# A change to a kernel

A Trainium2 kernel in raw Bass. Each change is traced through the code before it is run; then its result is given, and at the end why.

## The inputs

From the reference program:

~~~python
kernel_name = 'mk_lm_tower_d1_tok_ids256_r4_a9478b'
~~~

The reference program's inputs, by name, type and shape:

~~~text
x: int32 [128, 128]
L0_tok_emb_table: float32 [25001, 64]
L0_tok_geo_table: float32 [25001, 64]
L0_tok_visit_table: float32 [25001, 24]
L0_tok_w_item: float32 [64, 64]
L0_tok_b_item: float32 [64]
L0_tok_w_geo: float32 [64, 64]
L0_tok_b_geo: float32 [64]
L0_tok_w_visit: float32 [24, 64]
L0_tok_b_visit: float32 [64]
L0_tok_w_fuse: float32 [192, 64]
L0_tok_b_fuse: float32 [64]
L0_tok_ln_gamma: float32 [64]
L0_tok_ln_beta: float32 [64]
L0_attn_Wq: float32 [64, 64]
L0_attn_bq: float32 [64]
L0_attn_Wk: float32 [64, 64]
L0_attn_bk: float32 [64]
L0_attn_Wv: float32 [64, 64]
L0_attn_bv: float32 [64]
L0_attn_Wo: float32 [64, 64]
L0_attn_bo: float32 [64]
L0_ffn_attention_mask: float32 [8, 1, 1, 1024]
L0_ffn_wr: float32 [64, 1]
L0_ffn_br: float32 [1]
L0_ffn_w1: float32 [64, 256]
L0_ffn_b1: float32 [256]
L0_ffn_w2: float32 [256, 64]
L0_ffn_b2: float32 [64]
~~~

## The kernel

This version passes the check below. Parts that the changes do not touch are left out, as marked.

~~~python
from contextlib import ExitStack
import concourse.bass as bass
from concourse import mybir
F32 = mybir.dt.float32
F32R = mybir.dt.float32r
BF16 = mybir.dt.bfloat16
I32 = mybir.dt.int32
ALU = mybir.AluOpType
ACT = mybir.ActivationFunctionType
AX = mybir.AxisListType.X
P = 128
D = 64
VD = 24
FEAT = 2 * D + VD
HEADS = 4
HD = D // HEADS
VC = 32
HID = 4 * D
GB = 4
NG = P // GB
GT = GB * P
ROW = P // HEADS
KEEP = P // 2 - 1
LN_EPS = 1e-5
SCALE = HD ** -0.5
LOWEST = -3.0e38
FIRST = 4
TAIL = P - GB * 4
PARTS = ((0, TAIL), (TAIL, P))
DVE_SUMS = ((0, 16), (16, 8), (24, 8), (32, 8), (40, 8), (48, 8), (TAIL, 8), (P - GB, GB))
POOL_SUMS = ((56, 8), (64, 8), (72, 8), (80, 8), (88, 8), (96, 8), (104, 8), (TAIL + 8, 4))
ACT_SCALES = (1, 2, 3)
STORES = "PPPDDPPPPDDDDPDD"
_COLS = [
    ("w_q", P), ("w_k", P), ("w_v", P), ("w_1", HID),
    ("w_ig", P), ("w_vi", 2 * P), ("w_f", D), ("w_fv", P), ("w_2", 2 * D),
# ... lines 37 to 44 left out
PACKED = _at
def build(nc, ids, table, turned, packed, out):
    with ExitStack() as ctx:
        def sb(name, shape, dt=F32):
            return ctx.enter_context(nc.sbuf_tensor(name, shape, dt))
        def sem(name):
            return ctx.enter_context(nc.semaphore(name))
# ... lines 52 to 55 left out
        ident = w["ident"]
        ident_bf = sb("ident_bf", [P, P], BF16)
        ones = sb("ones", [P, P])
# ... lines 59 to 63 left out
        R = sb("R", [P, P, D])
        Y = sb("Y", [P, P, D])
        W = sb("W", [P, P])
        idx = [sb(f"idx{p}", [P, GB], I32) for p in range(2)]
        G = [sb(f"G{p}", [P, GB + 1, FEAT]) for p in range(2)]
# ... lines 69 to 90 left out
        V = [sb(f"V{p}", [P, GB, HEADS, VC]) for p in range(2)]
# ... lines 92 to 98 left out
        c3 = sb("c3", [P, GB, D])
# ... lines 100 to 104 left out
        wt_rank = sb("wt_rank", [P, P])
        left = sb("left", [P, P])
        top = sb("top", [P, 8])
        over = sb("over", [P, P])
        equal = sb("equal", [P, P])
        order = sb("order", [P, P])
        room = sb("room", [P, 1])
        coef_t = sb("coef_t", [P, P])
        coef = sb("coef", [P, P])
        psum = ctx.enter_context(nc.psum_tensor("psum", [P, 8, 512], F32))
        bank = [psum[:, n, :] for n in range(8)]
# ... lines 116 to 121 left out
        S = {n: sem(n) for n in (
# ... lines 123 to 135 left out
        )}
        wT_ready, vector_step, coefT_ready, cT_ready, coef_ready = (
            sem(n) for n in ("wT_ready", "vector_step", "coefT_ready", "cT_ready", "coef_ready"))
        scaled, summed, pool_scaled, pool_summed = (
            sem(n) for n in ("scaled", "summed", "pool_scaled", "pool_summed"))
        act_scaled = sem("act_scaled")
        stored = sem("stored")
        passed = sem("passed")
        def wait(eng, name, per, g, k=None, alone=False):
            k = per if k is None else k
            if type(g) is int:
                if g < 0:
                    return
                if g >= NG:
                    g, k = NG - 1, per
            eng.wait_ge(S[name], g * per + k)
            if alone and type(g) is not int:
                eng.sem_inc(passed, 1)
        def ends(eng, name, per, g, k=None, alone=False):
            if type(g) is int:
                wait(eng, name, per, g, k, alone)
        def on(g):
            return type(g) is not int or 0 <= g < NG
        def of(tile, g):
            return tile[:, bass.ds(g * GB, GB)]
        def pipeline(eng, step, ahead=2):
            turns = (NG - ahead - FIRST) // 2
            for i in range(-2, FIRST):
                step(i, i % 2, i // 2)
            with eng.Fori(0, turns) as t:
                for odd in range(2):
                    step(t * 2 + (FIRST + odd), odd, t + FIRST // 2)
            for i in range(FIRST + 2 * turns, NG - 2):
                step(i, i % 2, i // 2)
        def late(i):
            return type(i) is int and i >= NG
        def filling(i):
            return type(i) is int and i < 0
        def ffn_bank(d):
            return 1 if late(d + 1) else 6
        Q_BANKS, K_BANKS = (3, 4), (1, 2)
        def two_banks(banks, part=0):
            first, last = banks
            return psum[:, first:last + 1, part * 2 * P:(part + 1) * 2 * P]
        def by_row(tile):
            return tile.rearrange("p (r n) -> p r n", r=2)
# ... lines 182 to 195 left out
        def _(sp):
            sp.dma_start(ids_sb[:, :], ids).then_inc(ids_in, 16)
            sp.dma_start(wt[:, :], packed).then_inc(consts_in, 16)
            sp.wait_ge(zeros_ready, 3)
            def step(i, odd, half):
                c = i
                if on(c):
                    wait(sp, "max_t_ready", 1, c)
                    sp.dma_start(q_s[odd][HD:P:ROW, :].rearrange("h (b q) -> h b q", b=GB),
                                 max_t[:, :]).then_inc(S["max_row_in"], 16)
            pipeline(sp, step)
            step(NG - 2, 0, NG // 2 - 1)
            step(NG - 1, 1, NG // 2 - 1)
            def store(first, count):
                sp.dma_start(out[first:first + count, :, :].rearrange("b t d -> t b d"),
                             R[:, first:first + count, :]).then_inc(stored, 16)
            n_dve = n_pool = 0
            for who in STORES:
                if who == "D":
                    sp.wait_ge(summed, n_dve + 1)
                    store(*DVE_SUMS[n_dve])
                    n_dve += 1
                else:
                    sp.wait_ge(pool_summed, n_pool + 1)
                    store(*POOL_SUMS[n_pool])
                    n_pool += 1
            sp.wait_ge(stored, 16 * len(STORES))
        @block.gpsimd
        def _(pool):
            def fetch(g, par):
                wait(pool, "idx_ready", 1, g, alone=True)
                wait(pool, "gt_ready", 1, g - 2, alone=True)
                wait(pool, "gv_ready", 1, g - 2, alone=True)
                wait(pool, "u_ready", 1, g - 2, alone=True)
                for b in range(GB):
                    pool.indirect_dma_start(
                        G[par][:, b, :], None, turned if b >= 2 else table,
                        bass.IndirectOffsetOnAxis(ap=idx[par][:, b:b + 1], axis=0),
                    ).then_inc(gathered[par], 16)
            def rstd(ve, rs, src, dst, g):
                wait(pool, src, 1, g, alone=True)
                pool.tensor_tensor(rs[:, :], ve[:, :], minus_half[:, :], ALU.pow
                                   ).then_inc(S[dst], 1)
# ... lines 239 to 263 left out
            pool.wait_ge(consts_ready, 1)
            base(0, 0)
            def add_routed(n):
                first, count = POOL_SUMS[n]
                part = slice(first, first + count)
                pool.tensor_tensor(Y[:, part, :], Y[:, part, :],
                                   coef[:, part].unsqueeze(2).to_broadcast([P, count, D]),
                                   ALU.mult).then_inc(pool_scaled, 1)
                pool.wait_ge(pool_scaled, n + 1)
                pool.tensor_tensor(R[:, part, :], R[:, part, :], Y[:, part, :], ALU.add
                                   ).then_inc(pool_summed, 1)
            def weighted(d):
                wait(pool, "x3_ready", 1, d, alone=True)
                wait(pool, "w_ready", 1, d - 1, alone=True)
                pool.tensor_tensor(xw[:, :, :], x3[:, :, :],
                                   w["wr"].unsqueeze(1).to_broadcast([P, GB, D]), ALU.mult
                                   ).then_inc(S["xw_ready"], 1)
            def add_x3(d):
                wait(pool, "x3_ready", 1, d, alone=True)
                pool.tensor_tensor(of(R, d), of(R, d), x3[:, :, :], ALU.add
                                   ).then_inc(S["r_ready"], 1)
            def step(i, odd, half):
                a, d, nxt = i + 2, i - 2, i + 3
                if on(d):
                    rstd(ve3, rs3, "ve3_ready", "rs3_ready", d)
                if on(nxt):
                    fetch(nxt, 1 - odd)
                if on(a):
                    rstd(ve1, rs1, "ve1_ready", "rs1_ready", a)
                if on(nxt):
                    visit(nxt, 1 - odd, half + 1 + odd)
# ... lines 295 to 301 left out
                    rstd(ve2, rs2, "ve2_ready", "rs2_ready", a)
            pipeline(pool, step, ahead=3)
            rstd(ve3, rs3, "ve3_ready", "rs3_ready", NG - 4)
            weighted(NG - 4)
            add_x3(NG - 4)
            rstd(ve3, rs3, "ve3_ready", "rs3_ready", NG - 3)
            weighted(NG - 3)
            add_x3(NG - 3)
            pool.wait_ge(coef_ready, 1)
            wait(pool, "y_ready", 1, TAIL // GB - 1)
            add_routed(0)
            rstd(ve3, rs3, "ve3_ready", "rs3_ready", NG - 2)
            weighted(NG - 2)
            add_x3(NG - 2)
            add_routed(1)
            add_routed(2)
            rstd(ve3, rs3, "ve3_ready", "rs3_ready", NG - 1)
            weighted(NG - 1)
            add_x3(NG - 1)
            add_routed(3)
            add_routed(4)
            add_routed(5)
            add_routed(6)
            pool.wait_ge(coef_ready, 2)
            wait(pool, "y_ready", 1, NG - 2)
            add_routed(7)
        @block.scalar
        def _(act):
            def scale_routed(n):
                act.wait_ge(coef_ready, 1)
                wait(act, "y_ready", 1, TAIL // GB - 1)
                first, count = DVE_SUMS[n]
                for q in range(first, first + count):
                    last = act.activation(Y[:, q, :], Y[:, q, :], ACT.Copy, scale=coef[:, q:q + 1])
                last.then_inc(act_scaled, 1)
            act.wait_ge(consts_ready, 1)
            act.wait_ge(zeros_ready, 3)
            act.activation(table_for[0:1, 2:3], ident[0:1, 0:1], ACT.Gelu)
            def exponentials(c, h):
                ends(act, "pv_ready", 1, c - 1)
                wait(act, "st_ready", HEADS, c, h + 1)
                act.activation(prob[:, :, h, :], bank[h].rearrange("p (b q) -> p b q", b=GB),
                               ACT.Exp, scale=SCALE).then_inc(S["prob_ready"], 1)
            def hidden(d, m):
                ends(act, "f2_ready", 1, d - 1)
                wait(act, "f1_ready", 4, d)
                act.activation(by_row(hid[:, m, :]), two_banks((ffn_bank(d), ffn_bank(d) + 1), m),
                               ACT.Gelu_apprx_tanh, bias=w["b_1"][:, m:m + 1]
                               ).then_inc(S["hid_ready"], 1)
# ... lines 351 to 365 left out
            def values_out(e):
                wait(act, "pv_ready", 1, e)
                act.activation(pv_t[:, :], bank[5][:, :], ACT.Copy
                               ).then_inc(S["pvt_out"], 1)
# ... lines 370 to 378 left out
            def maxima_out(c):
                wait(act, "mt_ready", 1, c)
                ends(act, "max_row_in", 16, c - 1)
                act.activation(max_t[:, :], bank[0][0:GB * HEADS, 0:P], ACT.Copy
                               ).then_inc(S["max_t_ready"], 1)
            def x3_out(d):
                wait(act, "x3t_ready", 1, d)
                act.activation(x3t[:, :], bank[ffn_bank(d) + 1][:, 0:2 * P], ACT.Copy
                               ).then_inc(S["x3t_out"], 1)
            def load_for_ffn():
                act.activation(table_for[0:1, 0:1], ident[0:1, 0:1], ACT.Gelu_apprx_tanh)
            def queries_out(b, odd):
                wait(act, "q_ready", 2, b)
                ends(act, "st_ready", HEADS, b - 2)
                act.activation(by_row(q_s[1 - odd][:, :]), two_banks(Q_BANKS),
                               ACT.Identity, bias=w["b_q"]).then_inc(S["qs_ready"], 1)
            def load_for_exp():
                act.activation(table_for[0:1, 1:2], ident[0:1, 0:1], ACT.Exp)
# ... lines 397 to 442 left out
            queries_out(NG - 1, 0)
            hidden(NG - 4, 0)
            hidden(NG - 4, 1)
            exponentials(NG - 2, 2)
            exponentials(NG - 2, 3)
            exponentials(NG - 2, 0)
            exponentials(NG - 2, 1)
            x3_out(NG - 3)
            values_out(NG - 2)
            load_for_ffn()
            maxima_out(NG - 1)
            hidden(NG - 3, 0)
            hidden(NG - 3, 1)
            load_for_exp()
            exponentials(NG - 1, 0)
            exponentials(NG - 1, 1)
            exponentials(NG - 1, 2)
            exponentials(NG - 1, 3)
            values_out(NG - 1)
            x3_out(NG - 2)
            load_for_ffn()
            hidden(NG - 2, 0)
            hidden(NG - 2, 1)
            scale_routed(1)
            x3_out(NG - 1)
            scale_routed(2)
            hidden(NG - 1, 0)
            hidden(NG - 1, 1)
            scale_routed(3)
        @block.vector
        def _(dve):
            dve.wait_ge(ids_in, 16)
# ... lines 475 to 490 left out
            dve.wait_ge(vector_step, 2)
            dve.tensor_copy(wo_part[:, 1, :], wo_rest[:, 0, :]).then_inc(vector_step, 1)
            dve.wait_ge(vector_step, 3)
            dve.tensor_tensor(wo_rest[:, 1, :], wo_rest[:, 0, :], wo_part[:, 1, :], ALU.subtract
                              ).then_inc(vector_step, 1)
            dve.wait_ge(vector_step, 4)
            dve.tensor_copy(wo_part[:, 2, :], wo_rest[:, 1, :]).then_inc(consts_ready, 1)
            setup_steps = 4
            dve.wait_ge(consts_ready, 1)
            dve.wait_ge(zeros_ready, 3)
            def stats(src, st, done, g):
                for b in range(GB):
                    last = dve.bn_stats(st[:, b, :], src(b))
                last.then_inc(S[done], 1)
            def means(st, mv, st_done, mv_done, g):
                wait(dve, st_done, 1, g, alone=True)
                for b in range(GB):
                    last = dve.bn_aggr(mv[:, b, :], st[:, b, :])
                last.then_inc(S[mv_done], 1)
            def variances(mv, ve, mv_done, ve_done, g):
                wait(dve, mv_done, 1, g)
                dve.tensor_scalar(ve[:, :], mv[:, :, 1], LN_EPS, None, ALU.add
                                  ).then_inc(S[ve_done], 1)
            def over_features(column):
                return column.unsqueeze(2).to_broadcast([P, GB, D])
            def center(dst, src, mv, done, g):
                wait(dve, "mv" + done[1:], 1, g)
                dve.tensor_tensor(dst[:, :, :], src, over_features(mv[:, :, 0]), ALU.subtract
                                  ).then_inc(S[done], 1)
# ... lines 520 to 526 left out
            def done(ins):
                n[0] += 1
                ins.then_inc(vector_step, 1)
                dve.wait_ge(vector_step, n[0])
            def take_weights(part):
                rows = slice(0, PARTS[part][1] - PARTS[part][0])
                dve.wait_ge(wT_ready, part + 1)
                done(dve.tensor_scalar(wt_rank[rows, :], bank[4 * (1 - part)][rows, 0:P],
                                       w["br"][rows, :], None, ALU.add))
            def rounds(part, r0, r1):
                rows = slice(0, PARTS[part][1] - PARTS[part][0])
                for r in range(r0, r1):
                    src = left if r else wt_rank
                    done(dve.max(top[rows, :], src[rows, :]))
                    done(dve.match_replace(left[rows, :], top[rows, :], src[rows, :], LOWEST))
            def select(part):
                rows = slice(0, PARTS[part][1] - PARTS[part][0])
                done(dve.max(top[rows, :], left[rows, :]))
                done(dve.memset(top[rows, KEEP % 8:8], LOWEST))
                done(dve.match_replace(left[rows, :], top[rows, :], left[rows, :], LOWEST))
                dve.scalar_tensor_tensor(coef_t[rows, :], left[rows, :], LOWEST, wt_rank[rows, :],
                                         ALU.is_equal, ALU.mult).then_inc(coefT_ready, 1)
            def take_coef(part):
                dve.wait_ge(cT_ready, part + 1)
                first, end = PARTS[part]
                dve.tensor_copy(coef[:, first:end], bank[4][:, 0:end - first]
                                ).then_inc(coef_ready, 1)
                dve.wait_ge(coef_ready, part + 1)
            def add_routed(n):
                first, count = DVE_SUMS[n]
                part = slice(first, first + count)
                if n in ACT_SCALES:
                    dve.wait_ge(act_scaled, ACT_SCALES.index(n) + 1)
                else:
                    dve.tensor_tensor(Y[:, part, :], Y[:, part, :],
                                      coef[:, part].unsqueeze(2).to_broadcast([P, count, D]),
                                      ALU.mult).then_inc(scaled, 1)
                    dve.wait_ge(scaled, n + 1 - sum(m < n for m in ACT_SCALES))
                dve.tensor_tensor(R[:, part, :], R[:, part, :], Y[:, part, :], ALU.add
                                  ).then_inc(summed, 1)
            def ffn_out(d):
                wait(dve, "f2_ready", 1, d)
                dve.tensor_tensor(
                    of(Y, d), bank[ffn_bank(d) + 1][:, 0:GB * D].rearrange("p (b d) -> p b d", b=GB),
                    w["b2"].unsqueeze(1).to_broadcast([P, GB, D]), ALU.add
                ).then_inc(S["y_ready"], 1)
            def residual(d):
                wait(dve, "wo_ready", 1, d)
                dve.tensor_tensor(of(R, d), of(R, d),
                                  wo_bank(d)[:, 0:GB * D].rearrange("p (b d) -> p b d", b=GB),
                                  ALU.add).then_inc(S["h2_ready"], 1)
            def maxima(c, heads):
                for h in heads:
                    wait(dve, "s_ready", HEADS, c, h + 1)
                    dve.tensor_reduce(neg_max[:, GB * h:GB * h + GB],
                                      bank[h].rearrange("p (b k) -> p b k", b=GB),
                                      AX, ALU.max, negate=True).then_inc(S["max_ready"], 1)
# ... lines 584 to 592 left out
            def norm3(d):
                wait(dve, "rs3_ready", 1, d)
                ends(dve, "r_ready", 1, d - 1)
                ends(dve, "x3t_ready", 1, d - 1)
                wait(dve, "c3_ready", 1, d)
                scale(x3, c3, rs3, "x3_ready")
            def sums(e):
                wait(dve, "pb_ready", 1, e)
                dve.reciprocal(rsum[:, :, :], pv[:, :, :, HD]).then_inc(S["rsum_ready"], 1)
            def divide(e):
                wait(dve, "rsum_ready", 1, e)
                ends(dve, "ot_ready", 1, e - 1)
                dve.tensor_tensor(
                    o[:, :, 0:D].rearrange("p b (h d) -> p b h d", h=HEADS), pv[:, :, :, 0:HD],
                    rsum[:, :, :].unsqueeze(3).to_broadcast([P, GB, HEADS, HD]), ALU.mult
                ).then_inc(S["o_ready"], 1)
            def keys_out(b, odd):
                wait(dve, "k_ready", 2, b)
                ends(dve, "st_ready", HEADS, b - 2)
                dve.tensor_scalar(by_row(k_s[1 - odd][:, :]), two_banks(K_BANKS), w["b_k"],
                                  None, ALU.add).then_inc(S["ks_ready"], 1)
            def attention_out(e):
                wait(dve, "ot_ready", 1, e)
                dve.tensor_copy(o_t[:, :], bank[0][:, 0:2 * P].bitcast(BF16)
                                ).then_inc(S["o_t_ready"], 1)
# ... lines 618 to 622 left out
            def v_out(b, odd):
                wait(dve, "v_ready", 1, b)
                ends(dve, "pv_ready", 1, b - 2)
                dve.tensor_tensor(
                    V[1 - odd][:, :, :, 0:HD],
                    bank[4][:, 0:GB * D].rearrange("p (b h d) -> p b h d", b=GB, h=HEADS),
                    w["bv"].rearrange("p (h d) -> p h d", h=HEADS).unsqueeze(1).to_broadcast(
                        [P, GB, HEADS, HD]), ALU.add).then_inc(S["v_out"], 1)
# ... lines 631 to 643 left out
            def sums3(e):
                wait(dve, "h2_ready", 1, e, alone=True)
                stats(kept(e), st3, "st3_ready", e)
            def route(d):
                wait(dve, "xw_ready", 1, d)
                dve.tensor_reduce(of(W, d), xw[:, :, :], AX, ALU.add
                                  ).then_inc(S["w_ready"], 1)
            def step(i, odd, half):
# ... lines 652 to 663 left out
                    sums(e)
                if on(e):
                    divide(e)
                if on(b):
                    keys_out(b, odd)
                if on(e):
                    attention_out(e)
# ... lines 671 to 678 left out
                    center(c1, ft, mv1, "c1_ready", a)
                if on(a):
                    with_gamma(a)
                if on(b):
                    v_out(b, odd)
                if on(a):
                    masked(a)
# ... lines 686 to 713 left out
                    maxima(b, (3,))
                if on(d):
                    route(d)
            pipeline(dve, step, ahead=3)
            take_weights(0)
            center(c3, of(R, NG - 4), mv3, "c3_ready", NG - 4)
            norm2(NG - 1)
            norm3(NG - 4)
            maxima(NG - 2, (1,))
            sums(NG - 3)
            divide(NG - 3)
            keys_out(NG - 1, 0)
            attention_out(NG - 3)
            rounds(0, 0, 4)
            v_out(NG - 1, 0)
            residual(NG - 3)
            sums3(NG - 3)
            means(st3, mv3, "st3_ready", "mv3_ready", NG - 3)
            ffn_out(NG - 4)
            variances(mv3, ve3, "mv3_ready", "ve3_ready", NG - 3)
            center(c3, of(R, NG - 3), mv3, "c3_ready", NG - 3)
            route(NG - 4)
            rounds(0, 4, 6)
            norm3(NG - 3)
            maxima(NG - 1, (0, 1, 2, 3))
            sums(NG - 2)
            divide(NG - 2)
            attention_out(NG - 2)
            rounds(0, 6, KEEP // 8)
            select(0)
            residual(NG - 2)
            sums3(NG - 2)
            means(st3, mv3, "st3_ready", "mv3_ready", NG - 2)
            variances(mv3, ve3, "mv3_ready", "ve3_ready", NG - 2)
            center(c3, of(R, NG - 2), mv3, "c3_ready", NG - 2)
            ffn_out(NG - 3)
            route(NG - 3)
            take_coef(0)
            norm3(NG - 2)
            sums(NG - 1)
            divide(NG - 1)
            attention_out(NG - 1)
            route(NG - 2)
            residual(NG - 1)
            sums3(NG - 1)
            means(st3, mv3, "st3_ready", "mv3_ready", NG - 1)
            variances(mv3, ve3, "mv3_ready", "ve3_ready", NG - 1)
            center(c3, of(R, NG - 1), mv3, "c3_ready", NG - 1)
            wait(dve, "r_ready", 1, TAIL // GB - 1)
            add_routed(0)
            norm3(NG - 1)
            ffn_out(NG - 2)
            route(NG - 1)
            add_routed(1)
            take_weights(1)
            rounds(1, 0, KEEP // 8)
            select(1)
            ffn_out(NG - 1)
            add_routed(2)
            take_coef(1)
            add_routed(3)
            add_routed(4)
            add_routed(5)
            wait(dve, "r_ready", 1, NG - 1)
            add_routed(6)
            wait(dve, "y_ready", 1, NG - 1)
            add_routed(7)
        @block.tensor
        def _(pe):
            mm = nc.tensor.matmul
# ... lines 784 to 790 left out
            def attention_t(e):
                wait(pe, "o_ready", 1, e)
                wait(pe, "max_t_ready", 1, e + 1)
                for s in range(GB):
                    last = mm(bank[0][:, s * D:(s + 1) * D].bitcast(BF16),
                              o[:, s, :], ident_bf[:, :], start=True, stop=True,
                              is_transpose=True)
                last.then_inc(S["ot_ready"], 1)
            def project(e):
                wait(pe, "o_t_ready", 1, e)
                if late(e + 1):
                    ends(pe, "prob_ready", GB, e)
                else:
                    wait(pe, "hid_ready", 2, e - 1)
                for s in range(GB):
                    for n in range(3):
                        last = mm(wo_bank(e)[:, s * D:(s + 1) * D],
                                  o_t[0:D + 1, s * P:(s + 1) * P], wo_part[0:D + 1, n, :],
                                  start=(n == 0), stop=(n == 2))
                last.then_inc(S["wo_ready"], 1)
            def ffn_second(d):
                wait(pe, "hid_ready", 2, d)
                for s in range(GB):
                    for m in range(2):
                        last = mm(bank[ffn_bank(d) + 1][:, s * D:(s + 1) * D],
                                  hid[:, m, slot(s)[0]], w["w_2"][:, m * D:(m + 1) * D],
                                  start=(m == 0), stop=(m == 1))
                last.then_inc(S["f2_ready"], 1)
            def weights_t(part):
                first, end = PARTS[part]
                wait(pe, "w_ready", 1, end // GB - 1)
                wait(pe, "v_out", 1, NG - 2 + part)
                mm(bank[4 * (1 - part)][0:end - first, 0:P], W[:, first:end], ident,
                   start=True, stop=True, is_transpose=True).then_inc(wT_ready, 1)
            def coefficients(part):
                rows = slice(0, PARTS[part][1] - PARTS[part][0])
                pe.wait_ge(coefT_ready, part + 1)
                mm(bank[4][:, rows], coef_t[rows, :], ident[rows, rows],
                   start=True, stop=True, is_transpose=True).then_inc(cT_ready, 1)
            def values(odd):
                for s in range(GB):
# ... lines 832 to 836 left out
            def values_back(e):
                wait(pe, "pvt_out", 1, e)
                for s in range(GB):
                    last = mm(bank[5][:, s * P:(s + 1) * P], pv_t[:, s * P:(s + 1) * P], ident,
                              start=True, stop=True, is_transpose=True)
                last.then_inc(S["pb_ready"], 1)
# ... lines 843 to 862 left out
            def scores(c, odd):
                wait(pe, "ks_ready", 1, c)
                wait(pe, "qs_ready", 1, c)
                wait(pe, "prob_ready", HEADS, c - 1)
                for at in range(GB):
                    tok = slice(at * P, (at + 1) * P)
                    for h in range(HEADS):
                        rows = slice(ROW * h, ROW * h + ROW)
                        last = mm(bank[h][:, tok], q_s[odd][rows, tok], k_s[odd][rows, tok],
                                  start=True, stop=True, tile_position=(ROW * h, 0))
                        if at == GB - 1:
                            last.then_inc(S["s_ready"], 1)
# ... lines 875 to 893 left out
            def values_of(e, odd):
                ends(pe, "prob_ready", GB, e)
                ends(pe, "v_out", 1, e)
                wait(pe, "vt_out", 1, e + 3)
                values(odd)
# ... lines 899 to 915 left out
            def x3_t(d):
                wait(pe, "x3_ready", 1, d)
                ends(pe, "cat_ready", 1, d + 4)
                for j in range(2):
                    last = mm(bank[ffn_bank(d) + 1][:, j * P:(j + 1) * P],
                              x3[:, 2 * j:2 * j + 2, :].rearrange("p r d -> p (r d)"),
                              ident, start=True, stop=True, is_transpose=True)
                last.then_inc(S["x3t_ready"], 1)
            def maxima_t(c):
                wait(pe, "max_ready", GB, c)
                mm(bank[0][:, 0:P], neg_max[:, :], ident, start=True, stop=True,
                   is_transpose=True).then_inc(S["mt_ready"], 1)
# ... lines 928 to 949 left out
            def ffn_first(d):
                wait(pe, "x3t_out", 1, d)
                ends(pe, "fused_ready", 1, d + 4)
                for m in range(2):
                    for r in range(2):
                        rows = slice(r * D, r * D + D)
                        mm(bank[ffn_bank(d) + r][:, m * 2 * P:(m + 1) * 2 * P],
                           w["w_1"][rows, m * P:(m + 1) * P], x3t[rows, :],
                           start=True, stop=True, tile_position=(r * D, 0)
                           ).then_inc(S["f1_ready"], 1)
            def scores_back(c, odd):
                wait(pe, "max_row_in", 16, c)
                wait(pe, "o_t_ready", 1, c - 1)
                wait(pe, "qs_ready", 1, c + 1)
                wait(pe, "ks_ready", 1, c + 1)
                for at in range(GB):
                    scores_t(odd, at)
# ... lines 967 to 972 left out
            def step(i, odd, half):
# ... lines 974 to 1013 left out
                    ffn_first(d)
                if on(c):
                    scores_back(c, odd)
                if on(b):
                    v_product(b)
                if on(e):
                    project(e)
                if on(d):
                    ffn_second(d)
            pipeline(pe, step)
            scores(NG - 2, 0)
            wait(pe, "c1_ready", 1, NG - 1)
            values_of(NG - 3, 0)
            weights_t(0)
            x2_t(NG - 1)
            values_back(NG - 3)
            x3_t(NG - 4)
# ... lines 1031 to 1037 left out
            project(NG - 3)
            ffn_second(NG - 4)
            scores(NG - 1, 1)
            x3_t(NG - 3)
            values_of(NG - 2, 1)
            ffn_first(NG - 3)
            values_back(NG - 2)
            maxima_t(NG - 1)
            attention_t(NG - 2)
            project(NG - 2)
            scores_back(NG - 1, 1)
            ffn_second(NG - 3)
            coefficients(0)
            values_of(NG - 1, 0)
            x3_t(NG - 2)
            values_back(NG - 1)
            ffn_first(NG - 2)
            attention_t(NG - 1)
            project(NG - 1)
            ffn_second(NG - 2)
            x3_t(NG - 1)
            weights_t(1)
            ffn_first(NG - 1)
            ffn_second(NG - 1)
            coefficients(1)
def kernel(x, L0_tok_emb_table, L0_tok_geo_table, L0_tok_visit_table, L0_tok_w_item,
           L0_tok_b_item, L0_tok_w_geo, L0_tok_b_geo, L0_tok_w_visit, L0_tok_b_visit,
           L0_tok_w_fuse, L0_tok_b_fuse, L0_tok_ln_gamma, L0_tok_ln_beta, L0_attn_Wq, L0_attn_bq,
# ... lines 1066 to 1073 left out
        wide = np.zeros((wt.shape[0], HEADS, ROW), np.float32)
# ... lines 1075 to 1083 left out
        at = (s // 2) * P + (s % 2) * D
# ... lines 1085 to 1110 left out
    args = [nc.dram_tensor(n, a.shape, mybir.dt.from_np(a.dtype), kind="ExternalInput").ap()
            for n, a in arrays.items()]
    out = nc.dram_tensor("out", (P, P, D), F32, kind="ExternalOutput").ap()
# ... lines 1114 to 1117 left out
~~~

## The check

Each version is built for the chip and then run in the instruction-level simulator with its race detector on. The run must end, and the outputs must be finite and agree with the reference within bounds. A version can fail by a data race, a semaphore race, a deadlock, NaN or inf, wrong values, a read of memory that it has not written, or a refusal by the build. The simulator fills memory that was never written with NaN and refuses most reads of bytes that still belong to an earlier tile.

## Change 1, to the kernel above

~~~diff
--- before.py
+++ after.py
@@ -25,12 +25,16 @@
 SCALE = HD ** -0.5
 LOWEST = -3.0e38
 FIRST = 4
-TAIL = P - GB * 4
-PARTS = ((0, TAIL), (TAIL, P))
-DVE_SUMS = ((0, 16), (16, 8), (24, 8), (32, 8), (40, 8), (48, 8), (TAIL, 8), (P - GB, GB))
-POOL_SUMS = ((56, 8), (64, 8), (72, 8), (80, 8), (88, 8), (96, 8), (104, 8), (TAIL + 8, 4))
-ACT_SCALES = (1, 2, 3)
-STORES = "PPPDDPPPPDDDDPDD"
+HALF = P // 2
+TAIL = P - 2 * GB
+PARTS = ((0, HALF), (HALF, TAIL))
+SPLIT = 18
+SUMS = tuple((n, 8) for n in range(0, TAIL, 8)) + ((TAIL, GB),)
+ACT_SCALED = (2, 3, 4, 5, 6, 7, 8, 9, 11)
+POOL_SUMMED = (0, 1, 2, 3, 4, 5, 6, 7, 10)
+DVE_SUMMED = (8, 9, 11, 12, 13, 14, 15)
+STORES = POOL_SUMMED[:8] + DVE_SUMMED[:2] + (10,) + DVE_SUMMED[2:]
+LAST = (P - GB, GB)
 _COLS = [
     ("w_q", P), ("w_k", P), ("w_v", P), ("w_1", HID),
     ("w_ig", P), ("w_vi", 2 * P), ("w_f", D), ("w_fv", P), ("w_2", 2 * D),
@@ -105,10 +109,11 @@
         wt_rank = sb("wt_rank", [P, P])
         left = sb("left", [P, P])
         top = sb("top", [P, 8])
-        over = sb("over", [P, P])
-        equal = sb("equal", [P, P])
-        order = sb("order", [P, P])
-        room = sb("room", [P, 1])
+        lower = sb("lower", [P, P])
+        wb = sb("wb", [P, GB])
+        above = sb("above", [P, GB, P])
+        equal = sb("equal", [P, GB, P])
+        rank = sb("rank", [P, GB])
         coef_t = sb("coef_t", [P, P])
         coef = sb("coef", [P, P])
         psum = ctx.enter_context(nc.psum_tensor("psum", [P, 8, 512], F32))
@@ -136,9 +141,12 @@
         )}
         wT_ready, vector_step, coefT_ready, cT_ready, coef_ready = (
             sem(n) for n in ("wT_ready", "vector_step", "coefT_ready", "cT_ready", "coef_ready"))
+        rank_in, wb_ready, wide_ready, rank_done = (
+            sem(n) for n in ("rank_in", "wb_ready", "wide_ready", "rank_done"))
         scaled, summed, pool_scaled, pool_summed = (
             sem(n) for n in ("scaled", "summed", "pool_scaled", "pool_summed"))
         act_scaled = sem("act_scaled")
+        finished = sem("finished")
         stored = sem("stored")
         passed = sem("passed")
         def wait(eng, name, per, g, k=None, alone=False):
@@ -158,8 +166,8 @@
             return type(g) is not int or 0 <= g < NG
         def of(tile, g):
             return tile[:, bass.ds(g * GB, GB)]
-        def pipeline(eng, step, ahead=2):
-            turns = (NG - ahead - FIRST) // 2
+        def pipeline(eng, step, ahead=2, end=None):
+            turns = ((NG - ahead if end is None else end) - FIRST) // 2
             for i in range(-2, FIRST):
                 step(i, i % 2, i // 2)
             with eng.Fori(0, turns) as t:
@@ -174,6 +182,7 @@
         def ffn_bank(d):
             return 1 if late(d + 1) else 6
         Q_BANKS, K_BANKS = (3, 4), (1, 2)
+        RANK_BANK = {NG - 2: 0, NG - 1: 4}
         def two_banks(banks, part=0):
             first, last = banks
             return psum[:, first:last + 1, part * 2 * P:(part + 1) * 2 * P]
@@ -209,17 +218,15 @@
             def store(first, count):
                 sp.dma_start(out[first:first + count, :, :].rearrange("b t d -> t b d"),
                              R[:, first:first + count, :]).then_inc(stored, 16)
-            n_dve = n_pool = 0
-            for who in STORES:
-                if who == "D":
-                    sp.wait_ge(summed, n_dve + 1)
-                    store(*DVE_SUMS[n_dve])
-                    n_dve += 1
+            for n in STORES:
+                if n in POOL_SUMMED:
+                    sp.wait_ge(pool_summed, POOL_SUMMED.index(n) + 1)
                 else:
-                    sp.wait_ge(pool_summed, n_pool + 1)
-                    store(*POOL_SUMS[n_pool])
-                    n_pool += 1
-            sp.wait_ge(stored, 16 * len(STORES))
+                    sp.wait_ge(summed, DVE_SUMMED.index(n) + 1)
+                store(*SUMS[n])
+            sp.wait_ge(finished, 1)
+            store(*LAST)
+            sp.wait_ge(stored, 16 * (len(STORES) + 1))
         @block.gpsimd
         def _(pool):
             def fetch(g, par):
@@ -264,12 +271,18 @@
             pool.wait_ge(consts_ready, 1)
             base(0, 0)
             def add_routed(n):
-                first, count = POOL_SUMS[n]
+                first, count = SUMS[n]
                 part = slice(first, first + count)
-                pool.tensor_tensor(Y[:, part, :], Y[:, part, :],
-                                   coef[:, part].unsqueeze(2).to_broadcast([P, count, D]),
-                                   ALU.mult).then_inc(pool_scaled, 1)
-                pool.wait_ge(pool_scaled, n + 1)
+                if n in ACT_SCALED:
+                    pool.wait_ge(act_scaled, ACT_SCALED.index(n) + 1)
+                else:
+                    pool.wait_ge(coef_ready, 1 if first < HALF else 2)
+                    wait(pool, "y_ready", 1, (first + count) // GB - 1)
+                    pool.tensor_tensor(Y[:, part, :], Y[:, part, :],
+                                       coef[:, part].unsqueeze(2).to_broadcast([P, count, D]),
+                                       ALU.mult).then_inc(pool_scaled, 1)
+                    pool.wait_ge(pool_scaled,
+                                 sum(m not in ACT_SCALED for m in POOL_SUMMED if m <= n))
                 pool.tensor_tensor(R[:, part, :], R[:, part, :], Y[:, part, :], ALU.add
                                    ).then_inc(pool_summed, 1)
             def weighted(d):
@@ -288,6 +301,8 @@
                     rstd(ve3, rs3, "ve3_ready", "rs3_ready", d)
                 if on(nxt):
                     fetch(nxt, 1 - odd)
+                if type(i) is int and i == NG - 3:
+                    add_routed(0)
                 if on(a):
                     rstd(ve1, rs1, "ve1_ready", "rs1_ready", a)
                 if on(nxt):
@@ -302,35 +317,31 @@
                     rstd(ve2, rs2, "ve2_ready", "rs2_ready", a)
             pipeline(pool, step, ahead=3)
             rstd(ve3, rs3, "ve3_ready", "rs3_ready", NG - 4)
+            add_routed(1)
             weighted(NG - 4)
             add_x3(NG - 4)
+            add_routed(2)
             rstd(ve3, rs3, "ve3_ready", "rs3_ready", NG - 3)
             weighted(NG - 3)
             add_x3(NG - 3)
-            pool.wait_ge(coef_ready, 1)
-            wait(pool, "y_ready", 1, TAIL // GB - 1)
-            add_routed(0)
+            add_routed(3)
+            add_routed(4)
             rstd(ve3, rs3, "ve3_ready", "rs3_ready", NG - 2)
             weighted(NG - 2)
             add_x3(NG - 2)
-            add_routed(1)
-            add_routed(2)
+            add_routed(5)
+            add_routed(6)
             rstd(ve3, rs3, "ve3_ready", "rs3_ready", NG - 1)
             weighted(NG - 1)
             add_x3(NG - 1)
-            add_routed(3)
-            add_routed(4)
-            add_routed(5)
-            add_routed(6)
-            pool.wait_ge(coef_ready, 2)
-            wait(pool, "y_ready", 1, NG - 2)
             add_routed(7)
+            add_routed(10)
         @block.scalar
         def _(act):
             def scale_routed(n):
-                act.wait_ge(coef_ready, 1)
-                wait(act, "y_ready", 1, TAIL // GB - 1)
-                first, count = DVE_SUMS[n]
+                first, count = SUMS[n]
+                act.wait_ge(coef_ready, 1 if first < HALF else 2)
+                wait(act, "y_ready", 1, (first + count) // GB - 1)
                 for q in range(first, first + count):
                     last = act.activation(Y[:, q, :], Y[:, q, :], ACT.Copy, scale=coef[:, q:q + 1])
                 last.then_inc(act_scaled, 1)
@@ -443,32 +454,39 @@
             queries_out(NG - 1, 0)
             hidden(NG - 4, 0)
             hidden(NG - 4, 1)
+            load_for_exp()
             exponentials(NG - 2, 2)
             exponentials(NG - 2, 3)
             exponentials(NG - 2, 0)
             exponentials(NG - 2, 1)
+            scale_routed(2)
             x3_out(NG - 3)
             values_out(NG - 2)
             load_for_ffn()
+            scale_routed(3)
             maxima_out(NG - 1)
             hidden(NG - 3, 0)
             hidden(NG - 3, 1)
             load_for_exp()
+            scale_routed(4)
+            exponentials(NG - 1, 2)
+            exponentials(NG - 1, 3)
             exponentials(NG - 1, 0)
             exponentials(NG - 1, 1)
-            exponentials(NG - 1, 2)
-            exponentials(NG - 1, 3)
             values_out(NG - 1)
             x3_out(NG - 2)
             load_for_ffn()
+            scale_routed(5)
             hidden(NG - 2, 0)
             hidden(NG - 2, 1)
-            scale_routed(1)
+            scale_routed(6)
+            scale_routed(7)
             x3_out(NG - 1)
-            scale_routed(2)
+            scale_routed(8)
             hidden(NG - 1, 0)
             hidden(NG - 1, 1)
-            scale_routed(3)
+            scale_routed(9)
+            scale_routed(11)
         @block.vector
         def _(dve):
             dve.wait_ge(ids_in, 16)
@@ -495,7 +513,12 @@
                               ).then_inc(vector_step, 1)
             dve.wait_ge(vector_step, 4)
             dve.tensor_copy(wo_part[:, 2, :], wo_rest[:, 1, :]).then_inc(consts_ready, 1)
-            setup_steps = 4
+            dve.tensor_tensor_scan(left[:, :], ones[:, :], ident, 0.0, ALU.mult, ALU.add
+                                   ).then_inc(vector_step, 1)
+            dve.wait_ge(vector_step, 5)
+            dve.tensor_scalar(lower[:, :], left[:, :], 0.0, None, ALU.is_equal
+                              ).then_inc(vector_step, 1)
+            setup_steps = 6
             dve.wait_ge(consts_ready, 1)
             dve.wait_ge(zeros_ready, 3)
             def stats(src, st, done, g):
@@ -531,8 +554,9 @@
             def take_weights(part):
                 rows = slice(0, PARTS[part][1] - PARTS[part][0])
                 dve.wait_ge(wT_ready, part + 1)
-                done(dve.tensor_scalar(wt_rank[rows, :], bank[4 * (1 - part)][rows, 0:P],
-                                       w["br"][rows, :], None, ALU.add))
+                dve.tensor_scalar(wt_rank[rows, :], bank[4][rows, 0:P], w["br"][rows, :],
+                                  None, ALU.add).then_inc(rank_in, 1)
+                dve.wait_ge(rank_in, part + 1)
             def rounds(part, r0, r1):
                 rows = slice(0, PARTS[part][1] - PARTS[part][0])
                 for r in range(r0, r1):
@@ -551,17 +575,50 @@
                 first, end = PARTS[part]
                 dve.tensor_copy(coef[:, first:end], bank[4][:, 0:end - first]
                                 ).then_inc(coef_ready, 1)
-                dve.wait_ge(coef_ready, part + 1)
+            def with_bias(g):
+                wait(dve, "w_ready", 1, g)
+                dve.tensor_scalar(wb[:, :], of(W, g), w["br"], None, ALU.add
+                                  ).then_inc(wb_ready, 1)
+            def compare(g):
+                dve.wait_ge(wide_ready, g - TAIL // GB + 1)
+                for b in range(GB):
+                    wide, own = bank[RANK_BANK[g]][:, b * P:(b + 1) * P], wb[:, b:b + 1]
+                    last = dve.scalar_tensor_tensor(equal[:, b, :], wide, own, lower[:, :],
+                                                    ALU.is_equal, ALU.mult)
+                done(last)
+                for b in range(GB):
+                    wide, own = bank[RANK_BANK[g]][:, b * P:(b + 1) * P], wb[:, b:b + 1]
+                    last = dve.scalar_tensor_tensor(above[:, b, :], wide, own, equal[:, b, :],
+                                                    ALU.is_gt, ALU.add)
+                done(last)
+                done(dve.tensor_reduce(rank[:, :], above[:, :, :], AX, ALU.add))
+                dve.scalar_tensor_tensor(of(coef, g), rank[:, :], float(KEEP), wb[:, :],
+                                         ALU.is_lt, ALU.mult).then_inc(rank_done, 1)
+                dve.wait_ge(rank_done, g - TAIL // GB + 1)
+            def shift_routed(g):
+                done(dve.tensor_tensor(c3[:, :, :], over_features(of(coef, g)),
+                                       w["b2"].unsqueeze(1).to_broadcast([P, GB, D]), ALU.mult))
+                wait(dve, "r_ready", 1, g)
+                done(dve.tensor_tensor(of(R, g), of(R, g), c3[:, :, :], ALU.add))
+            def finish(g):
+                wait(dve, "f2_ready", 1, g)
+                for b in range(GB):
+                    at = g * GB + b
+                    last = dve.scalar_tensor_tensor(
+                        R[:, at, :], bank[ffn_bank(g) + 1][:, b * D:(b + 1) * D],
+                        coef[:, at:at + 1], R[:, at, :], ALU.mult, ALU.add)
+                last.then_inc(finished, 1)
             def add_routed(n):
-                first, count = DVE_SUMS[n]
+                first, count = SUMS[n]
                 part = slice(first, first + count)
-                if n in ACT_SCALES:
-                    dve.wait_ge(act_scaled, ACT_SCALES.index(n) + 1)
+                if n in ACT_SCALED:
+                    dve.wait_ge(act_scaled, ACT_SCALED.index(n) + 1)
                 else:
                     dve.tensor_tensor(Y[:, part, :], Y[:, part, :],
                                       coef[:, part].unsqueeze(2).to_broadcast([P, count, D]),
                                       ALU.mult).then_inc(scaled, 1)
-                    dve.wait_ge(scaled, n + 1 - sum(m < n for m in ACT_SCALES))
+                    dve.wait_ge(scaled, sum(m not in ACT_SCALED for m in DVE_SUMMED if m <= n))
+                wait(dve, "r_ready", 1, (first + count) // GB - 1)
                 dve.tensor_tensor(R[:, part, :], R[:, part, :], Y[:, part, :], ALU.add
                                   ).then_inc(summed, 1)
             def ffn_out(d):
@@ -664,6 +721,10 @@
                     sums(e)
                 if on(e):
                     divide(e)
+                if type(i) is int and SPLIT < i <= SPLIT + KEEP // 8:
+                    rounds(0, i - SPLIT - 1, i - SPLIT)
+                if type(i) is int and i == SPLIT + KEEP // 8 + 1:
+                    select(0)
                 if on(b):
                     keys_out(b, odd)
                 if on(e):
@@ -679,6 +740,10 @@
                     center(c1, ft, mv1, "c1_ready", a)
                 if on(a):
                     with_gamma(a)
+                if type(i) is int and i == SPLIT:
+                    take_weights(0)
+                if type(i) is int and i == SPLIT + KEEP // 8 + 2:
+                    take_coef(0)
                 if on(b):
                     v_out(b, odd)
                 if on(a):
@@ -714,8 +779,7 @@
                     maxima(b, (3,))
                 if on(d):
                     route(d)
-            pipeline(dve, step, ahead=3)
-            take_weights(0)
+            pipeline(dve, step, ahead=3, end=SPLIT)
             center(c3, of(R, NG - 4), mv3, "c3_ready", NG - 4)
             norm2(NG - 1)
             norm3(NG - 4)
@@ -724,60 +788,59 @@
             divide(NG - 3)
             keys_out(NG - 1, 0)
             attention_out(NG - 3)
-            rounds(0, 0, 4)
             v_out(NG - 1, 0)
             residual(NG - 3)
             sums3(NG - 3)
             means(st3, mv3, "st3_ready", "mv3_ready", NG - 3)
-            ffn_out(NG - 4)
             variances(mv3, ve3, "mv3_ready", "ve3_ready", NG - 3)
             center(c3, of(R, NG - 3), mv3, "c3_ready", NG - 3)
+            ffn_out(NG - 4)
             route(NG - 4)
-            rounds(0, 4, 6)
             norm3(NG - 3)
             maxima(NG - 1, (0, 1, 2, 3))
             sums(NG - 2)
             divide(NG - 2)
             attention_out(NG - 2)
-            rounds(0, 6, KEEP // 8)
-            select(0)
+            route(NG - 3)
+            take_weights(1)
+            rounds(1, 0, 1)
             residual(NG - 2)
             sums3(NG - 2)
             means(st3, mv3, "st3_ready", "mv3_ready", NG - 2)
             variances(mv3, ve3, "mv3_ready", "ve3_ready", NG - 2)
             center(c3, of(R, NG - 2), mv3, "c3_ready", NG - 2)
+            rounds(1, 1, 3)
+            norm3(NG - 2)
             ffn_out(NG - 3)
-            route(NG - 3)
-            take_coef(0)
-            norm3(NG - 2)
             sums(NG - 1)
             divide(NG - 1)
+            rounds(1, 3, 4)
             attention_out(NG - 1)
-            route(NG - 2)
             residual(NG - 1)
             sums3(NG - 1)
             means(st3, mv3, "st3_ready", "mv3_ready", NG - 1)
             variances(mv3, ve3, "mv3_ready", "ve3_ready", NG - 1)
             center(c3, of(R, NG - 1), mv3, "c3_ready", NG - 1)
-            wait(dve, "r_ready", 1, TAIL // GB - 1)
-            add_routed(0)
+            route(NG - 2)
+            with_bias(NG - 2)
             norm3(NG - 1)
+            rounds(1, 4, KEEP // 8)
+            select(1)
             ffn_out(NG - 2)
+            compare(NG - 2)
+            take_coef(1)
             route(NG - 1)
-            add_routed(1)
-            take_weights(1)
-            rounds(1, 0, KEEP // 8)
-            select(1)
-            ffn_out(NG - 1)
-            add_routed(2)
-            take_coef(1)
-            add_routed(3)
-            add_routed(4)
-            add_routed(5)
-            wait(dve, "r_ready", 1, NG - 1)
-            add_routed(6)
-            wait(dve, "y_ready", 1, NG - 1)
-            add_routed(7)
+            with_bias(NG - 1)
+            add_routed(8)
+            compare(NG - 1)
+            shift_routed(NG - 1)
+            add_routed(9)
+            add_routed(11)
+            add_routed(12)
+            add_routed(13)
+            finish(NG - 1)
+            add_routed(14)
+            add_routed(15)
         @block.tensor
         def _(pe):
             mm = nc.tensor.matmul
@@ -819,9 +882,15 @@
             def weights_t(part):
                 first, end = PARTS[part]
                 wait(pe, "w_ready", 1, end // GB - 1)
-                wait(pe, "v_out", 1, NG - 2 + part)
-                mm(bank[4 * (1 - part)][0:end - first, 0:P], W[:, first:end], ident,
+                mm(bank[4][0:end - first, 0:P], W[:, first:end], ident,
                    start=True, stop=True, is_transpose=True).then_inc(wT_ready, 1)
+            def wide(g):
+                pe.wait_ge(wb_ready, g - TAIL // GB + 1)
+                for b in range(GB):
+                    last = mm(bank[RANK_BANK[g]][:, b * P:(b + 1) * P],
+                              wb[:, b:b + 1].to_broadcast([P, P]), ident,
+                              start=True, stop=True, is_transpose=True)
+                last.then_inc(wide_ready, 1)
             def coefficients(part):
                 rows = slice(0, PARTS[part][1] - PARTS[part][0])
                 pe.wait_ge(coefT_ready, part + 1)
@@ -916,6 +985,7 @@
             def x3_t(d):
                 wait(pe, "x3_ready", 1, d)
                 ends(pe, "cat_ready", 1, d + 4)
+                ends(pe, "y_ready", 1, d - 1)
                 for j in range(2):
                     last = mm(bank[ffn_bank(d) + 1][:, j * P:(j + 1) * P],
                               x3[:, 2 * j:2 * j + 2, :].rearrange("p r d -> p (r d)"),
@@ -1014,17 +1084,24 @@
                     ffn_first(d)
                 if on(c):
                     scores_back(c, odd)
+                if type(i) is int and i == SPLIT:
+                    wait(pe, "qs_ready", 1, b)
+                    weights_t(0)
+                    pe.wait_ge(rank_in, 1)
+                if type(i) is int and i == SPLIT + KEEP // 8 + 2:
+                    wait(pe, "qs_ready", 1, b)
+                    coefficients(0)
+                    pe.wait_ge(coef_ready, 1)
                 if on(b):
                     v_product(b)
                 if on(e):
                     project(e)
                 if on(d):
                     ffn_second(d)
-            pipeline(pe, step)
+            pipeline(pe, step, end=SPLIT)
             scores(NG - 2, 0)
             wait(pe, "c1_ready", 1, NG - 1)
             values_of(NG - 3, 0)
-            weights_t(0)
             x2_t(NG - 1)
             values_back(NG - 3)
             x3_t(NG - 4)
@@ -1038,28 +1115,32 @@
             project(NG - 3)
             ffn_second(NG - 4)
             scores(NG - 1, 1)
+            values_of(NG - 2, 1)
             x3_t(NG - 3)
-            values_of(NG - 2, 1)
+            values_back(NG - 2)
             ffn_first(NG - 3)
-            values_back(NG - 2)
             maxima_t(NG - 1)
             attention_t(NG - 2)
             project(NG - 2)
             scores_back(NG - 1, 1)
+            wait(pe, "v_out", 1, NG - 1)
+            weights_t(1)
             ffn_second(NG - 3)
-            coefficients(0)
             values_of(NG - 1, 0)
+            values_back(NG - 1)
             x3_t(NG - 2)
-            values_back(NG - 1)
+            attention_t(NG - 1)
             ffn_first(NG - 2)
-            attention_t(NG - 1)
             project(NG - 1)
             ffn_second(NG - 2)
             x3_t(NG - 1)
-            weights_t(1)
+            wide(NG - 2)
+            pe.wait_ge(rank_in, 2)
+            coefficients(1)
             ffn_first(NG - 1)
+            pe.wait_ge(coef_ready, 2)
+            wide(NG - 1)
             ffn_second(NG - 1)
-            coefficients(1)
 def kernel(x, L0_tok_emb_table, L0_tok_geo_table, L0_tok_visit_table, L0_tok_w_item,
            L0_tok_b_item, L0_tok_w_geo, L0_tok_b_geo, L0_tok_w_visit, L0_tok_b_visit,
            L0_tok_w_fuse, L0_tok_b_fuse, L0_tok_ln_gamma, L0_tok_ln_beta, L0_attn_Wq, L0_attn_bq,
~~~

### Trace

1. The hunks in order.
- Constants: HALF=64, TAIL=120, PARTS=((0,64),(64,120)), SPLIT=18, sixteen SUMS, owner lists, LAST=(124,4).
- SBUF: `over`, `order`, `room` go; `lower`, `wb`, `above`, `rank` arrive; `equal` grows.
- Semaphores: rank_in, wb_ready, wide_ready, rank_done, finished.
- `pipeline` takes `end`; RANK_BANK maps 30 to bank 0 and 31 to bank 4.
- SP: stores follow owners, and the last waits `finished`.
- Pool and ACT: routed chunks are interleaved with the tail; exp order 2,3,0,1; one more exp load.
- DVE: scan and `lower` in setup; part 0 selection in steps 18 to 27; with_bias, compare, shift_routed, finish.
- PE: part 0 transposes in steps 18 and 27, `wide`, a y_ready wait in x3_t, a reordered tail.

2. Chunk coverage. SUMS 0 to 14 cover 0:120, SUMS[15] is 120:124 and LAST is 124:128. ACT calls 2,3,4,5,6,7,8,9,11, exactly ACT_SCALED. Pool calls 0 to 7 then 10; DVE calls 8,9,11 to 15. Chunk 8 waits act_scaled 7, chunk 11 waits 9. pool_scaled targets are 1, 2, 3 for chunks 0, 1, 10. DVE targets are 1 to 4 for 12 to 15. SP waits 16*17. All counts match.

3. Are all steps run? DVE and PE have end=18, so turns=7: Fori runs 4 to 17, then integers 18 to 29. Pool has 12 turns, then 28 and 29, so `i == NG - 3` is met. Rounds run at 19 to 25 (seven), select at 26, take_coef at 27. Integer steps turn `ends` into real waits, such as cat_ready(d+4), the same step's group a. The integer warm-up waits likewise, with indices clamped at 31.

4. Can step 18 block? DVE stops in take_weights(0) for wT_ready 1. PE gets there after scores_back(18), which needs o_t_ready 17; attention_out(17) precedes take_weights. weights_t(0) needs w_ready 15, from an earlier step, and qs_ready 19 from ACT. PE then waits rank_in 1 before v_product(19) writes bank 4 again, and DVE's v_out(19) follows. Step 27 repeats this with coef_ready 1. The rest of PE's step is left out; nothing printed needs a DVE result after take_weights.

5. Does `lower` hold the right mask? The scan gives left[p,j]=1 for j>=p; `is_equal` 0 gives 1 for j<p. Step counts are 5 and 6 with setup_steps=6, and a wait on 5 separates the pair. Who writes `ones` before the scan? That writer is left out, and the printed zeros_ready wait comes after the scan; lines 475 to 490 are left out too. `ident` has the same gap, though consts processing precedes it. This remains an uncertainty, not a shown fault.

6. Does ranking agree with max/match_replace? `wide` transposes a broadcast column, so row j holds wb[k] over k. `equal` is (wide==own)*lower, `above` adds wide>own, and the reduction counts larger values plus earlier ties. `rank < 63` keeps 63, the same as seven rounds of 8 plus 7. Each scalar_tensor_tensor has one PSUM input and SBUF operands starting at partition 0. Four 128-column pieces fill one 2 KiB bank. The transpose is fp32 in and out.

7. Is bank 0 free for wide(30)? project(31) has waited o_t_ready 31, so attention_out read it, and prob_ready 31 for the exponentials. with_bias(30) follows residual(31), whose h2_ready was waited in sums3, so an unseen wo_bank(31) is covered. Bank 4: weights_t(1) follows `wait v_out 31`; coefficients(1) follows rank_in 2; wide(31) follows coef_ready 2. Closed.

8. wb reuse: with_bias(31) follows compare(30), which waited wide_ready 1 and rank_done 1. wide(31) waits wb_ready 2. Both readers are done.

9. take_coef(1) lost its self-wait. The first DVE reader of those columns is add_routed(12), after add_routed(8) waited act_scaled 7; ACT's scale_routed(8) had waited coef_ready 2. The chain orders it. compare writes 120:128, disjoint, with rank_done waited. The Trainium skill's VectorE page warns that the `DRAIN` after every DVE op does not make a same-engine read-after-write safe, so this chain is what counts.

10. norm3(30) now precedes ffn_out(29). Would x3_t(30) overwrite bank 7 early? `ends(pe, "y_ready", 1, d - 1)` waits for ffn_out(29), whose f2_ready comes from ffn_second(29), earlier on PE. x3_t(31) waits y_ready 30; ffn_second(30) precedes it and ffn_out(30) does not need x3t 31. In warm-up, x3_t(1) waits y_ready 0, and ffn_out(0) needs only ffn_second(0).

11. Tail cycle through Pool and ACT. add_routed(2) needs scale_routed(2) after exponentials(30), which depend on scores_back(30) and attention_out(29), not rs3 29. add_routed(4) needs scale_routed(4) after hidden(29), from norm3(29), whose rs3 was issued earlier. maxima(31) follows norm3(29) and needs scores(31) after exp 30. rs3 30 then follows. add_routed(6) needs hidden(30), from x3 30, already enabled; rs3 31 follows. take_weights(1) needs w_ready 29 from route(29), with xw 29 issued before add_routed(3). No cycle.

12. After scale_routed(7), ACT does x3_out(31), then waits coef_ready 2. That needs select(1), compare(30) and coefficients(1), all before ffn_first(31), so hidden(31) follows. add_routed(8) needs only scale 8. finish(31) gets f2 31.

13. finish computes bank 2 times coef plus R, while shift_routed added coef*b2 after r_ready 31; the sum equals the former result. c3's last reader is norm3(31), earlier on DVE, and the vector_step waits of rounds and select between them cover that read. The last store waits `finished`, on the fourth instruction. DVE sums now wait r_ready per chunk; Pool's R inputs are its own add_x3 writes, which the w_ready waits in `weighted` cover through route's wait on xw_ready.

14. Space: additions are 512+16+2048+2048+16=4640 B, removals 1540 B, net 3100 B; the total cannot be formed. Five semaphores are added, with the full count unprinted.

15. Weighing: no printed fault follows. The riskiest new access is wide(31) into bank 4 while take_coef(1) may read it, closed by `pe.wait_ge(coef_ready, 2)`. The residue is the unseen writer of `ones` and the unseen step lines. The forecast is a pass.

Verdict before the run: it passes the check (chance of passing: 77 in 100).

### Result

The version passed the check.

## Why change 1 passed

A near version failed with a data race:

~~~text
PsumBankConflict: PSUM bank conflict (core 0): PE WRITE(psum) and the earlier DVE READ(psum) both use PSUM bank 7, partitions 0-31, and nothing orders them: the earlier instruction is DVE instruction #1589 and engine PE is only synchronized with DVE instructions through #1588.
Prior Instruction I-3069 : DVE TensorTensor wait:S[f2_ready]>=30 out=[dt.float32@Y_set+7424:[[8192, 128], [1, 256]]] in=[dt.float32@psum_set+3584:[[4096, 128], [1, 256]], dt.float32@wt_set+1728:[[1864, 128], [0, 4], [1, 64]]] op=AluOpType.add  update:S[y_ready]++1
[cut]
~~~

From that version to this one:

~~~diff
--- before.py
+++ after.py
@@ -986,4 +986,5 @@
                 wait(pe, "x3_ready", 1, d)
                 ends(pe, "cat_ready", 1, d + 4)
+                ends(pe, "y_ready", 1, d - 1)
                 for j in range(2):
                     last = mm(bank[ffn_bank(d) + 1][:, j * P:(j + 1) * P],
~~~

The change moves `norm3(NG - 2)` ahead of `ffn_out(NG - 3)` on the Vector queue. `ffn_bank(29)` and `ffn_bank(30)` both return 6, so `x3_t(30)` on PE writes the bank 7 that `ffn_out(29)` reads. In the kernel before the change, `ffn_out(NG - 3)` came first. The wait on x3_ready for group 30 therefore also covered that read. After the move that wait covers nothing behind `norm3(30)`. The line `ends(pe, "y_ready", 1, d - 1)` makes PE wait for `ffn_out(29)` itself.

The near version differs only by lacking this line. Its message names the DVE TensorTensor with `S[f2_ready]>=30`, output offset 7424 = 29*4*64, and PSUM offset 3584 = 7*512. That is `ffn_out(29)` reading bank 7. PE was synchronized through #1588, one instruction short of #1589; #1588 is likely `norm3(30)`. The printed message gives no id for the PE write, which is likely the first transpose of `x3_t(30)`.

The deciding rule stands in the message and on the Trainium skill's PSUM page: a PE write and a Vector read of one bank and quadrant need an order. The added wait cannot block, since `ffn_second(29)` stands before `x3_t(30)` on PE. `x3_t(31)` writes bank 2 and does not meet this hazard.

On a chip. No chip run of this version is shown, and a pass in the simulator leaves that open.

The trace in hindsight. The forecast was right. Step 10 decided it: it found the swapped order of `norm3(30)` and `ffn_out(29)`, bank 7, and the y_ready wait that closes it. Step 15 ranked `wide(31)` against `take_coef(1)` as the riskiest access; the near version's run shows the step 10 pair failing, and the `wide(31)` pair without its wait is not run.

Step 12 has one false phrase, "all before ffn_first(31)". On PE only `wide(30)` and `coefficients(1)` precede it; `compare(30)` is on DVE and no wait orders it with `ffn_first(31)`. The no-deadlock finding stands. Step 6 is also too broad where it says that each `scalar_tensor_tensor` has one PSUM input: the last one in `compare` reads `rank` and `wb`, both in SBUF. Its finding on the ranking stands.

Steps 4 and 5 rested partly on left-out lines. The pass settles, for the simulator, the doubts about the writer of `ones`, the unseen step lines and the fit of the added tiles.

To carry over. When a reorder on the Vector queue puts a producer ahead of a PSUM read that its semaphore used to cover, check that the next PE writer of that bank waits on the read's own semaphore, or on another that still covers the read, and that the read can finish without that writer.
